# A change to a kernel

A Trainium2 kernel in Tile. Each change is traced through the code before it is run; then its result is given, and at the end why.

## The inputs

From the reference program:

~~~python
kernel_name = 'mk_gnn_preln_d2_gnn_r8_89a80f'
~~~

The reference program's inputs, by name, type and shape:

~~~text
x: float32 [6250, 64]
src: int32 [206250]
dst: int32 [206250]
edge_attr_64: float32 [206250, 64]
edge_weight: float32 [206250]
L0_gnn_W1: float32 [128, 64]
L0_gnn_b1: float32 [64]
L0_gnn_W2: float32 [64, 64]
L0_gnn_b2: float32 [64]
L0_gnn_U1: float32 [128, 64]
L0_gnn_c1: float32 [64]
L0_gnn_U2: float32 [64, 64]
L0_gnn_c2: float32 [64]
~~~

## The kernel

This version passes the check below. Parts that the changes do not touch are left out, as marked.

~~~python
from contextlib import ExitStack
import numpy as np
import concourse.bass as bass
from concourse import mybir
from concourse.masks import make_identity
from concourse._compat import with_exitstack
F32 = mybir.dt.float32
BF16 = mybir.dt.bfloat16
F16 = mybir.dt.float16
I16 = mybir.dt.int16
I32 = mybir.dt.int32
AF = mybir.ActivationFunctionType
ALU = mybir.AluOpType
AX = mybir.AxisListType
PSUM = bass.MemoryType.PSUM
DRAM = bass.MemoryType.DRAM
P = 128
D = 64
W = 64
CT = 16
HC = CT // 2
SC = 4 * CT
# ... lines 23 to 32 stand in the diff
CF = 2
TR = 11
GBUF = 5
FILL = 2
SLICE = 5
HP = 800
GB = (4, 4, 8, 8, 8, 8)
EQ = 231
A_END = 0.84
SINGLE = 3
QC = 4 * BC
UC = 64
# ... lines 45 to 47 left out
class Dims:
    def __init__(self, n, e):
        self.n, self.e = n, e
        self.nb = -(-n // P)
        self.np_ = self.nb * P
        self.t = -(-e // P)
        self.nch = -(-(self.t + 2) // CT)
        self.tp = self.nch * CT
        self.nsc = -(-self.tp // SC)
        self.ep = self.tp * P
        self.nchunk = -(-self.np_ // BC)
        self.out_shape = (2 * D, (self.nchunk + 1) // 2, BC)
        self.banks, b = [], 0
        for k in (4, 2, 1):
            while b + k <= self.nb - (SINGLE if k > 1 else 0):
                self.banks.append((b, k))
# ... lines 64 to 66 left out
        self.bank_of = np.repeat(np.arange(self.nbank), [n for _, n in self.banks])
        self.npair = self.np_ // 2
        c = (np.arange(self.tp) + 0.5) * P * n / e
        self.ws = np.clip(np.round((c - W / 2) / 2) * 2, 0, self.np_ - W).astype(np.int64)
# ... lines 71 to 74 left out
def host_inputs(x, src, dst, edge_attr_64, edge_weight, dm):
# ... lines 76 to 92 left out
    return {
# ... lines 94 to 103 left out
        "dst_r": np.ascontiguousarray(np.concatenate([runs(dq), np.append(runs(dq)[1:, 0], dq[-1:])[:, None]], 1)),
# ... lines 105 to 110 left out
def gnn(ctx: ExitStack, tc, dm: Dims, a, out):
    nc = tc.nc
    NB, NPD, TP, NCH, NCK, NPR = dm.nb, dm.np_, dm.tp, dm.nch, dm.nchunk, dm.npair
    BANKS = dm.banks
    NPB = -(-NPR // P)
    NU = NPD // UC
    UPC = BC // UC
    cp = ctx.enter_context(tc.tile_pool(name="cp", bufs=1))
    dr = ctx.enter_context(tc.tile_pool(name="dr", bufs=1, space=DRAM))
    st = ctx.enter_context(tc.tile_pool(name="st", bufs=2))
    ident = cp.tile([P, P], F32, name="ident")
    make_identity(nc, ident)
    iot_i = cp.tile([P, P], I32, name="iot_i")
    nc.gpsimd.iota(iot_i, pattern=[[1, P]], base=0, channel_multiplier=0)
    pb98_i = cp.tile([P, NPB], I32, name="pb98_i")
    nc.gpsimd.iota(pb98_i, pattern=[[2 * NB * P, NPB]], base=0, channel_multiplier=2 * NB)
    cmp_i = cp.tile([P, NB], I32, name="cmp_i")
    nc.gpsimd.iota(cmp_i, pattern=[[P, NB]], base=0, channel_multiplier=1)
    iot = cp.tile([P, P], F32, name="iot")
    ident16 = cp.tile([P, P], F16, name="ident16")
    iot4 = cp.tile([P, P, 4], F16, name="iot4")
    iev4 = cp.tile([P, W // 2, 4], F16, name="iev4")
    ones = cp.tile([P, 1], F32, name="ones")
    nc.gpsimd.memset(ones, 1.0)
    ones16 = cp.tile([P, 1], F16, name="ones16")
    nc.gpsimd.memset(ones16, 1.0)
    pb98 = cp.tile([P, NPB], F32, name="pb98")
# ... lines 138 to 143 stand in the diff
    wb = cp.tile([D + 1, D], F32, name="wb")
# ... lines 145 to 158 stand in the diff
    etab = dr.tile([dm.ep, 3], F32, name="etab")
    JS = NB - SINGLE
    adr = [dr.tile([dm.cols(k) // UC, P, JS, UC], F32, name=f"adr{k}") for k in range(NCK)]
    asd = [dr.tile([P, SINGLE, min(QC, NPD - q)], F32, name=f"asd{q}") for q in range(0, NPD, QC)]
    def gather(to, table, idx):
        nc.gpsimd.indirect_dma_start(
            out=to, out_offset=None, in_=table, in_offset=bass.IndirectOffsetOnAxis(ap=idx, axis=0)
        )
    gp = ctx.enter_context(tc.tile_pool(name="gp", bufs=GBUF))
    ip = ctx.enter_context(tc.tile_pool(name="ip", bufs=2))
    srcs = {}
    def load_src(k):
        if k < dm.nsc:
            srcs[k] = ip.tile([P, SC], I32, tag="src", name="src")
            nc.scalar.dma_start(srcs[k], a["src_c"][k])
    def gathers(c):
        if c == 0:
            load_src(0)
# ... lines 177 to 185 stand in the diff
    for first, end, step in OFFS:
        for c in range(max(8, int(first * NCH)), int(end * NCH) - 1, step):
            lead[c] = min(step, c - offs[-1]) if offs else step
            offs.append(c)
    gs = {c: gathers(c) for c in range(raw)}
    def half(k):
        return slice((k % 2) * D, (k % 2) * D + D)
    def layer_norm(x, k, tag, pool, sq_tag):
        s = st.tile([P, k], F32, tag=f"{tag}s", name=f"{tag}s", bufs=3)
        nc.vector.tensor_reduce(s, x, axis=AX.X, op=ALU.add)
        nc.vector.tensor_scalar(s, s, -1.0 / D, None, op0=ALU.mult)
        nc.vector.tensor_tensor(x, x, s[:, :, None].to_broadcast([P, k, D]), op=ALU.add)
        yield
        sq = pool.tile([P, k, D], F32, tag=sq_tag, name="lnsq")
        nc.scalar.activation(sq, x, AF.Square)
        yield
        ve = st.tile([P, k], F32, tag=f"{tag}ve", name=f"{tag}ve")
        nc.vector.tensor_reduce(ve, sq, axis=AX.X, op=ALU.add)
        nc.vector.tensor_scalar(ve, ve, 1.0 / D, EPS, op0=ALU.mult, op1=ALU.add)
        yield
        sd = st.tile([P, k], F32, tag=f"{tag}sd", name=f"{tag}sd")
        nc.scalar.activation(sd, ve, AF.Sqrt)
        yield
        r = root_end(k, tag, ve, sd)
        nc.vector.scalar_tensor_tensor(
            x, x, 0.0, r[:, :, None].to_broadcast([P, k, D]), op0=ALU.max, op1=ALU.mult
        )
    def root_end(k, tag, ve, sd):
        r = st.tile([P, k], F32, tag=f"{tag}r", name=f"{tag}r")
        nc.vector.reciprocal(r, sd)
        q = st.tile([P, k], F32, tag=f"{tag}q", name=f"{tag}q")
        nc.vector.tensor_tensor(q, r, r, op=ALU.mult)
        nc.vector.tensor_tensor(q, q, ve, op=ALU.mult)
        nc.vector.tensor_scalar(q, q, -0.5, 1.5, op0=ALU.mult, op1=ALU.add)
        nc.vector.tensor_tensor(r, r, q, op=ALU.mult)
        return r
    def rstd_of(mv, k, tag):
        ve = st.tile([P, k], F32, tag=f"{tag}ve", name=f"{tag}ve")
        nc.vector.tensor_scalar(ve, mv[:, :, 1], EPS, None, op0=ALU.add)
        sd = st.tile([P, k], F32, tag=f"{tag}sd", name=f"{tag}sd")
        nc.scalar.activation(sd, ve, AF.Sqrt)
        return lambda: rstd_end(mv, k, tag, ve, sd)
    def rstd_end(mv, k, tag, ve, sd):
        r = root_end(k, tag, ve, sd)
        nm = st.tile([P, k], F32, tag=f"{tag}nm", name=f"{tag}nm")
        nc.vector.scalar_tensor_tensor(nm, mv[:, :, 0], -1.0, r, op0=ALU.mult, op1=ALU.mult)
        return r, nm
    def stats(mv, s, tag):
        bs = st.tile([P, 6], F32, tag=f"{tag}bs", name=f"{tag}bs", bufs=4)
        nc.vector.bn_stats(bs, s)
        nc.vector.bn_aggr(mv, bs)
    def update_loads(k, pool):
        b0, nb = BANKS[k]
        n0, nk = b0 * P, nb * P
        hb = pool.tile([D, BC], F32, tag="hb", name="hb", bufs=1)
        q0, q1 = b0 // 2 * P, -(-(b0 + nb) // 2) * P
        for r in range(2):
            if nb > 1 or b0 % 2 == r:
                nc.sync.dma_start(
                    hb[:, :nk].rearrange("d (q r n) -> d q r n", r=min(2, nb), n=P)[:, :, r if nb > 1 else 0, :],
                    htd[half(r), q0:q1].rearrange("d (q n) -> d q n", n=P),
                )
# ... lines 248 to 259 stand in the diff
            nc.tensor.matmul(
                pn[:, i * D : (i + 1) * D], gt[:, i * P : (i + 1) * P], u2c, start=True, stop=True
            )
        xs = xb[:, :nb, :]
        nc.vector.tensor_tensor(xs, pn[:, : nb * D].rearrange("p (b d) -> p b d", d=D), xs, op=ALU.add)
        mv = st.tile([P, nb, 2], F32, tag="umv", name="umv")
        for i in range(nb):
            stats(mv[:, i, :], xs[:, i, :], "u")
        rs = rstd_of(mv, nb, "u")
        r, nm = rs()
        for i in range(nb):
# ... lines 271 to 277 stand in the diff
        tc.tile_pool(name="pre", bufs=2) as pre,
        tc.tile_pool(name="prep", bufs=2, space=PSUM) as prep,
        tc.manual_schedule(engines={mybir.EngineType.DVE, mybir.EngineType.Activation, mybir.EngineType.PE}),
    ):
        x_nm = pre.tile([P, NB, D], F32, name="x_nm", bufs=1)
        groups = []
        for n in GB + (NB,):
            g0 = groups[-1][1] if groups else 0
            if g0 < NB:
                groups.append((g0, min(NB, g0 + n)))
        w1a, w1b = (cp.tile([P, P], F32, name=n) for n in ("w1a", "w1b"))
        for w in (w1a, w1b):
            nc.vector.memset(w, 0.0)
        warm = st.tile([P, 1], F32, tag="warm", name="warm", bufs=1)
        nc.scalar.activation(warm, ones, AF.Sqrt)
        def load_x(i):
            g0, g1 = groups[i]
            (nc.scalar if i % 2 else nc.sync).dma_start(x_nm[:, g0:g1, :], a["xb"][:, g0:g1, :])
        for i in range(len(groups)):
            load_x(i)
        for h in range(2):
# ... lines 299 to 304 stand in the diff
        nc.scalar.dma_start(wst, a["ws"].to_broadcast([P, TP]))
        for h in range(2):
            nc.sync.dma_start(w1b[half(h), half(h)], a["w1"][D : 2 * D])
        u1a = cp.tile([D, D], F32, name="u1a")
        nc.sync.dma_start(u1a, a["u1"][0:D])
        u1b = cp.tile([D, D], F32, name="u1b")
        nc.sync.dma_start(u1b, a["u1"][D : 2 * D])
        u2c = cp.tile([D + 1, D], F32, name="u2c")
        nc.sync.dma_start(u2c[:D], a["u2"])
        nc.sync.dma_start(u2c[D : D + 1], a["c2"])
        w2t = cp.tile([D, D + 1], F32, name="w2t")
        nc.sync.dma_start(w2t[:, :D], a["w2t"])
        nc.sync.dma_start(w2t[:, D : D + 1], a["b2"])
        c1 = cp.tile([D, 1], F32, name="c1")
# ... lines 319 to 323 left out
        def transpose(k):
            pt = prep.tile([P, BC], F32, tag="pt", name="pt", bufs=3)
            hb = hbs[k] = pre.tile([P, BC], F32, tag="hb", name="hb", bufs=3)
            for i, (b, n) in enumerate(pairs(k)):
                nc.tensor.transpose(
                    pt[: n * D, i * P : (i + 1) * P], x_nm[:, b : b + n, :].rearrange("p b d -> p (b d)"), ident
                )
            for n in (2, 1):
                js = [i for i, q in enumerate(pairs(k)) if q[1] == n]
                if js:
                    to = slice(js[0] * P, (js[-1] + 1) * P)
                    nc.scalar.copy(hb[: n * D, to], pt[: n * D, to])
                    nc.sync.dma_start(htd[: n * D, k * BC + to.start : k * BC + to.stop], hb[: n * D, to])
        def table(k):
            n8 = min(NB, 8 * k + 8) - 8 * k
            hb = hbs.pop(k)
            pp = prep.tile([P, 8, D], F32, tag="pp", name="pp")
            for i, (b, n) in enumerate(pairs(k)):
                nc.tensor.matmul(
                    pp[:, 2 * i : 2 * i + n, :],
                    hb[: n * D, i * P : (i + 1) * P],
                    w1a[: n * D, : n * D],
                    start=True,
                    stop=True,
                )
            tb = pre.tile([P, 8, D], F32, tag="tb", name="tb", bufs=3)
            nc.vector.tensor_tensor(
                tb[:, :n8, :], pp[:, :n8, :], b1b[:, None, :].to_broadcast([P, n8, D]), op=ALU.add
            )
# ... lines 353 to 358 stand in the diff
        for i in range(len(groups) + 3):
            step(i)
            step(i)
            step(i - 1)
            step(i - 1)
            step(i - 2)
# ... lines 365 to 370 left out
        assert kp == NK8
        nc.vector.tensor_copy(iot, iot_i)
        nc.vector.tensor_tensor(dsr16, di, wst, op=ALU.subtract)
        nc.vector.tensor_copy(iot4, iot[:, :, None].to_broadcast([P, P, 4]))
        nc.vector.tensor_scalar(iev4, iot4[:, : W // 2, :], 2.0, None, op0=ALU.mult)
        nc.vector.tensor_copy(ident16, ident)
        nc.vector.tensor_copy(pb98, pb98_i)
        nc.vector.tensor_copy(cmp16, cmp_i[:, :, None].to_broadcast([P, NB, 4]))
# ... lines 379 to 387 stand in the diff
            nc.vector.tensor_reduce(f1, v, axis=AX.X, op=red)
            nc.vector.tensor_scalar(fl[:, j : j + 1], f1, lim, None, op0=op)
        flag(0, dsr16, ALU.min, ALU.is_lt, 0.0)
        flag(1, dsr16, ALU.max, ALU.is_ge, float(W))
    def edge_tables(pool):
        nq = -(-TP // EQ)
        mm = pool.tile([P, 3, nq], F32, tag="mm", name="mm", bufs=1)
        for q in range(nq):
            x0, x1 = q * EQ, min(TP, (q + 1) * EQ)
            n = x1 - x0
            t = pool.tile([P, 8 * EQ + 1], F32, tag="ar", name="et")
# ... lines 399 to 402 left out
            nc.scalar.dma_start(dri, a["dst_r"][:, x0 : x1 + 1])
            nc.scalar.dma_start(sri, a["src_r"][:, x0:x1])
            nc.scalar.dma_start(wri, a["w_r"][:, x0:x1])
            nc.vector.tensor_scalar(hi, sri, 7, None, op0=ALU.arith_shift_right)
            nc.vector.scalar_tensor_tensor(e3[:, :, 1], dri[:, :n], float(NB), hi, op0=ALU.mult, op1=ALU.add)
            nc.vector.tensor_scalar(lo, sri, 127, None, op0=ALU.bitwise_and)
            nc.scalar.copy(e3[:, :, 0], lo)
            nc.vector.tensor_scalar(e3[:, :, 2], wri, WMAX, -WMAX, op0=ALU.min, op1=ALU.max)
            nc.sync.dma_start(etab.rearrange("(p t) c -> p t c", p=P)[:, x0:x1, :], e3)
            nc.vector.tensor_tensor(hi, dri[:, 1:], dri[:, :n], op=ALU.subtract)
            nc.vector.tensor_reduce(mm[:, 0, q : q + 1], hi, axis=AX.X, op=ALU.min)
            nc.vector.tensor_reduce(mm[:, 1, q : q + 1], wri, axis=AX.X, op=ALU.min)
            nc.vector.tensor_reduce(mm[:, 2, q : q + 1], wri, axis=AX.X, op=ALU.max)
        for j, (red, op, lim) in enumerate(
            ((ALU.min, ALU.is_lt, 0.0), (ALU.min, ALU.is_le, -WMAX), (ALU.max, ALU.is_ge, WMAX))
        ):
            f2 = pool.tile([P, 1], F32, tag="f2", name="f2")
            nc.vector.tensor_reduce(f2, mm[:, j, :], axis=AX.X, op=red)
            nc.vector.tensor_scalar(fl[:, 2 + j : 3 + j], f2, lim, None, op0=op)
    def windows(t, starts, unit):
        s, w = int(dm.ws[t]) // unit, W // unit
        res = []
        for k in range(len(starts) - 1):
            x0, x1 = max(s, starts[k]), min(s + w, starts[k + 1])
            if x0 < x1:
                res.append((k, x0 - starts[k], x1 - starts[k], x0 - s))
        return res
    nwin, pwin = {}, {}
    last = {}
    node_starts = [b0 * P for b0, _ in BANKS] + [NPD]
    pair_starts = list(range(0, NPR, BC)) + [NPR]
    for t in range(TP):
        nwin[t] = windows(t, node_starts, 1)
        for k, x0, x1, o in windows(t, pair_starts, 2):
            pwin.setdefault(k, []).append((t, x0, x1, o))
        for k, *_ in nwin[t]:
            last[k] = t
    with ExitStack() as fs:
        pool = lambda n, b, **k: fs.enter_context(tc.tile_pool(name=n, bufs=b, **k))
        ep = pool("ep", 4)
        op = pool("op", 2)
        og = pool("og", 2)
        late = ExitStack()
        ar = late.enter_context(tc.tile_pool(name="ar", bufs=AR))
        pp, lp, sg = (late.enter_context(tc.tile_pool(name=n, bufs=2)) for n in ("ppp", "lp", "sg"))
        psq = pool("psq", 1, space=PSUM)
        psg = pool("psg", 1, space=PSUM)
        psa = pool("psa", 2, space=PSUM)
# ... lines 451 to 469 stand in the diff
            ps = psd.tile([P, BC], F32, tag="pd", name="pr")
            groups = {}
            for t, *rest in pwin[k]:
                groups.setdefault(t // (4 * CT), []).append((t, *rest))
# ... lines 474 to 480 stand in the diff
                    .rearrange("p (q i) -> p q i", i=4)[:, :, None, :]
                    .to_broadcast([P, n // 4, W // 2, 4]),
                    iev4[:, None, :, :].to_broadcast([P, n // 4, W // 2, 4]),
                    op=ALU.is_lt,
                )
                for t, x0, x1, o in ws:
                    j = t - g * 4 * CT
                    nc.tensor.matmul(
                        ps[0:1, x0:x1],
                        ones16,
                        cm[:, j // 4, o : o + x1 - x0, j % 4],
                        start=new,
                        stop=True,
                        skip_group_check=True,
                    )
                    new = False
            bs = pp.tile([1, BC], F32, tag="bs", name="bs", bufs=1)
            nc.sync.dma_start(bs[:, :n_], a["base"][:, BC * k : BC * k + n_])
            nc.vector.tensor_tensor(bs[:, :n_], ps[0:1, :n_], bs[:, :n_], op=ALU.add)
            pc = psw.tile([P, BC], F32, tag="pw", name="pc")
            for i in range(-(-n_ // P)):
                m = min(P, n_ - i * P)
                nc.tensor.matmul(pc[:m, i : i + 1], bs[:, i * P : i * P + m], ones[0:1], start=True, stop=True)
                b = k * BC // P + i
                nc.vector.tensor_scalar(
# ... lines 506 to 511 stand in the diff
            gather(pg[:m].rearrange("p e c -> p (e c)"), etab, rpi[:m, b : b + 1])
            ets[b] = pg
        def pair_block(b):
            m = min(P, NPR - b * P)
            pg = ets[b]
            p16 = pp.tile([P, 4, P], F16, tag="p16", name="p16")
            nc.vector.tensor_copy(p16[:m, 0, :], pg[:m, :, 0])
            nc.vector.tensor_scalar(
                p16[:m, 1, :], pg[:m, :, 1], pb98[:m, b : b + 1], 2000.0, op0=ALU.subtract, op1=ALU.min
            )
            nc.vector.tensor_scalar(p16[:m, 2, :], pg[:m, :, 2], WS, None, op0=ALU.mult)
# ... lines 523 to 530 stand in the diff
                nc.tensor.transpose(pt[:, s, :m], p16[:m, s, :], ident16[:m, :m])
            et = pp.tile([P, 4, P], F16, tag="et", name="et")
            nc.scalar.copy(et[:, :, :m], pt[:, :, :m])
            ets[b] = et
        done_banks = 0
        avail = {}
# ... lines 537 to 546 left out
        def batch(u, h):
# ... lines 548 to 555 left out
            lt = lp.tile([P, 4, P, 4], F16, tag="lt", name="lt")
            nc.vector.tensor_tensor(
                lt,
                iot4[:, None, :, :].to_broadcast([P, 4, P, 4]),
                sl[0].to_broadcast([P, 4, P, 4]),
# ... lines 561 to 563 left out
            hk = lp.tile(hsh, F16, tag="hk", name="hk", bufs=1)
            nc.vector.tensor_tensor(
                hk, iot4[:, None, : 2 * NB, :].to_broadcast(hsh), sl[1].to_broadcast(hsh), op=ALU.is_equal
# ... lines 567 to 572 left out
            for q in range(4):
                fill(FILL)
                ps = psw.tile([P, NB, 8], F32, tag="pw", name="pw")
                for i in range(4):
                    to = ps[:, :, 2 * i : 2 * i + 2].rearrange("p h d -> p d h")
                    for s, w in enumerate(wh):
                        nc.tensor.matmul(
# ... lines 580 to 584 left out
                            skip_group_check=True,
# ... lines 586 to 599 left out
        def direct(u):
# ... lines 601 to 603 left out
            if nj:
# ... lines 605 to 609 left out
                to = outt[half(c), c // 2, ul * UC : (ul + 1) * UC]
# ... lines 611 to 625 left out
        def load(item, v):
            b, parts = item
            j0, nj = BANKS[b]
            for cs in parts:
                t = (tail or ar).tile([P, 4 * UPC, UC], F32, tag="ar", name="ar")
# ... lines 631 to 637 left out
                if b >= dm.single:
                    q, x = divmod(cs[0] * BC, QC)
# ... lines 640 to 642 left out
                if cs is not parts[-1]:
                    yield
        def take_load(it):
            v = {}
            loads.append(load(it, v))
            loaded.append((it, v))
        def dense(item, v):
            b, parts = item
            j0, nj = BANKS[b]
            for p in sorted({c // 2 for cs in parts for c in cs}):
                two = [c for cs in parts for c in cs if c // 2 == p]
                pd = psd.tile([P, BC], F32, tag="pd", name="pd")
                for j in range(nj):
                    for c in two:
                        n = dm.cols(c)
                        nc.tensor.matmul(
                            pd[half(c), :n], h2[:, j0 + j, :], v[c][:, :, j, :], start=j == 0, stop=j == nj - 1
                        )
                    yield
                if len(two) == 2 and dm.cols(two[1]) == BC:
                    to = outt[:, two[0] // 2, :]
                    nc.vector.tensor_tensor(to, pd, to, op=ALU.add)
                else:
                    for c in two:
                        to = outt[half(c), c // 2, : dm.cols(c)]
                        nc.vector.tensor_tensor(to, pd[half(c), : dm.cols(c)], to, op=ALU.add)
        def finish(k, ac):
            nonlocal done_banks
# ... lines 671 to 678 stand in the diff
            for i in range(nb):
                nc.tensor.matmul(pd[half(c), i * P : (i + 1) * P], xb[:, i, :], ident, start=True, stop=True)
            done_banks = k + 1
            if not tail:
                queue.extend((k, c) for c in stored if avail[c] <= k < dm.single)
            to = outt[half(c), c // 2, o : o + nk]
            nc.vector.tensor_tensor(to, pd[half(c), :nk], to, op=ALU.add)
        def raw_rows(gh):
            for _ in layer_norm(gh, HC, "r", ar, "ar"):
                pass
            to = ar.tile([P, HC // 2 * P], F32, tag="ar", name="rawt")
            pt = psw.tile([P, BC], F32, tag="pw", name="pt")
            for i in range(HC // 2):
# ... lines 692 to 698 stand in the diff
        NPK = -(-NPR // BC)
        loads = []
        def tiles_of(c, h):
            n = max(0, min(HC, dm.t - c * CT - h * HC))
            return n, (n - OFF if c in offs and h == 1 else n)
        def load_ea(c, h):
            if c < NCH:
                n = HC // 2 * P
                eas[c, h] = ep.tile([P, n], F32, tag="ea", name="ea")
                i = nc.sync.dma_start(eas[c, h], a["ea_t"][c, :, h * n : (h + 1) * n]).ins
                with tc.issue_after(i):
                    some_loads((TL + h) // 2 if tail else 1)
        def q_products(c, h):
            n, ng = tiles_of(c, h)
            if not n:
# ... lines 714 to 763 stand in the diff
                    )
        k32s = {}
        def load_keys(c):
            n = OFF * P
            e0 = ((c + 1) * CT - OFF) * P
            k32s[c] = og.tile([P, n], I32, tag="k32", name="k32", bufs=1)
            nc.sync.dma_start(
                k32s[c], a["src_r"].rearrange("p t -> (p t)")[None, e0 : e0 + n].to_broadcast([P, n])
            )
        def product_gather(c):
            n = OFF * P
            k32 = k32s.pop(c)
            k16 = og.tile([P, n], I16, tag="k16", name="k16", bufs=1)
            nc.scalar.copy(k16, k32)
            kq = k16.rearrange("p (q i) -> p q i", i=4)[:, None, :, :]
            ps = psg.tile([P, n], F32, tag="pg", name="pgt")
            parts = list(range(0, NB, HG))
            for q, b0 in enumerate(parts):
                m = min(HG, NB - b0)
                sh = [P, m, n // 4, 4]
                o = og.tile([P, HG, n // 4, 4], F16, tag="ohg", name="ohg")
                if (q + 1) * NACT // len(parts) > q * NACT // len(parts):
                    sq = og.tile([P, HG, n], BF16, tag="sq", name="sq", bufs=1)
                    for i in range(m):
                        nc.scalar.activation(sq[:, i, :], k16, AF.Square, bias=cneg[:, b0 + i : b0 + i + 1])
                    nc.scalar.activation(
                        o[:, :m].rearrange("p m q i -> p m (q i)"), sq[:, :m, :], AF.Relu, bias=ones, scale=-1.0
                    )
                else:
                    nc.vector.tensor_tensor(
                        o[:, :m], kq.to_broadcast(sh), cmp16[:, b0 : b0 + m, None, :].to_broadcast(sh), op=ALU.is_equal
                    )
                for i in range(m):
                    nc.tensor.matmul(
                        ps,
                        tab16[:, b0 + i].rearrange("p s d -> p (s d)"),
# ... lines 800 to 804 left out
            g = og.tile([P, n], F32, tag="gtt", name="gtt", bufs=1)
# ... lines 806 to 852 left out
        fin = set()
        load_ea(0, 0)
        load_ea(0, 1)
        for c in range(NCH):
            units = list(range(upto[c - 1] if c else 0, upto[c]))
            if c >= raw:
                gs[c] = gathers(c)
            with tc.high_priority(offset=HP):
# ... lines 861 to 866 left out
                for k in sorted(acc):
                    assert len(acc) <= 2
                    if last[k] < (c + 1) * CT or c == NCH - 1:
                        finish(k, acc.pop(k))
# ... lines 871 to 874 left out
            if c == 0:
                edge_tables(ar)
# ... lines 877 to 879 left out
            for u in units:
                if u % 4 == 0:
                    pair_block(u // 4)
                batch(u, 0)
                batch(u, 1)
                store(u)
                fill(100)
                fills.append(direct(u))
            while gathered < min(NPB, 4 * min(c + 1, NPK)) and 4 * (gathered - 1) <= upto[c]:
# ... lines 889 to 895 stand in the diff
                    pace = -(-NPS // lead[o])
            advance_products(pace)
            for o in offs:
                if c + 1 + lead[o] == o:
                    load_keys(o)
            for h in range(2):
                load_ea(c + 1, h)
            for k in range(len(BANKS)):
                if k >= done_banks and k not in fin and last[k] < (c + 2) * CT and len(uloads) < 2:
                    uloads[k] = update_loads(k, op)
                    fin.add(k)
# ... lines 907 to 923 left out
    with ExitStack() as ss:
        sp = ss.enter_context(tc.tile_pool(name="sp", bufs=1))
        psg = ss.enter_context(tc.tile_pool(name="psg", bufs=2, space=PSUM))
        pss = ss.enter_context(tc.tile_pool(name="pss", bufs=2, space=PSUM))
        f1 = sp.tile([P, 1], F32, name="f1")
        nc.vector.tensor_reduce(f1, fl, axis=AX.X, op=ALU.add)
# ... lines 930 to 936 stand in the diff
            bas_i = sp.tile([P, NB], I32, name="bas_i")
            nc.gpsimd.iota(bas_i, pattern=[[P, NB]], base=0, channel_multiplier=0)
            bas = sp.tile([P, NB], F32, name="bas")
            nc.vector.tensor_copy(bas, bas_i)
            dst_i = sp.tile([P, TP], I32, name="dst_i")
            nc.sync.dma_start(dst_i, a["dst_t"])
            w_f = sp.tile([P, TP], F32, name="w_f")
            nc.sync.dma_start(w_f, a["w_t"])
            src_i = sp.tile([P, dm.nsc, SC], I32, name="src_i")
            nc.sync.dma_start(src_i, a["src_c"].rearrange("s p t -> p s t"))
            src_i = src_i.rearrange("p s t -> p (s t)")
            def one(first, cols, i, ea):
                r = sp.tile([P, D + 1], F32, tag="r", name="r")
                nc.vector.memset(r[:, D : D + 1], 1.0)
                g = sp.tile([P, D], F32, tag="sg", name="sg")
                gather(g, tab if first else tab2, cols["ic"][:, i : i + 1])
                if first:
                    pq = pss.tile([P, BC], F32, tag="pd", name="pq")
# ... lines 955 to 961 stand in the diff
                db = sp.tile([P, NB], F32, tag="db", name="db")
                nc.vector.tensor_tensor(db, cols["dc"][:, i : i + 1].to_broadcast([P, NB]), bas, op=ALU.subtract)
                for b0 in range(0, NB, BG):
                    b1 = min(NB, b0 + BG)
                    oh = sp.tile([P, BG, P], F32, tag="soh", name="soh", bufs=2)
                    nc.vector.tensor_tensor(
                        oh[:, : b1 - b0],
                        db[:, b0:b1, None].to_broadcast([P, b1 - b0, P]),
                        iot[:, None, :].to_broadcast([P, b1 - b0, P]),
# ... lines 971 to 973 left out
                    for b in range(b0, b1):
                        nc.tensor.matmul(pg[:, b - b0, :], oh[:, b - b0, :], r, start=True, stop=True)
                    nc.vector.tensor_tensor(agg[:, b0:b1, :], pg[:, : b1 - b0, :], agg[:, b0:b1, :], op=ALU.add)
            def slow(first):
                nc.vector.memset(agg, 0.0)
                with tc.For_i(0, TP, CT) as t0:
                    ea = None
                    if first:
                        ea = sp.tile([P, HC * P], F32, tag="sea", name="sea")
                        nc.sync.dma_start(ea, a["ea_t"].rearrange("c f e -> (c f) e")[bass.ds(t0 * (P // CT), P), :])
                    cols = {}
                    for nm, dt, v in (("ic", I32, src_i), ("dc", F32, dst_i), ("wc", F32, w_f)):
                        cols[nm] = sp.tile([P, CT], dt, tag=nm, name=nm)
                        nc.vector.tensor_copy(cols[nm], v[:, bass.ds(t0, CT)])
                    for i in range(CT):
                        one(first, cols, i, ea)
                for k, (b0, nb) in enumerate(BANKS):
                    n0, nk = b0 * P, nb * P
                    hb, xb = update_loads(k, sp)
                    if not first:
                        nc.sync.dma_start(
                            xb[:, :nb, :], xtab[n0 : n0 + nk, :].rearrange("(b p) d -> p b d", p=P)
                        )
                        ab = agg[:, b0 : b0 + nb, :D]
                        nc.vector.tensor_tensor(ab, ab, xb[:, :nb, :], op=ALU.add)
                    pt = psg.tile([P, BC], F32, tag="pg", name="pt")
                    for i in range(nb):
                        nc.tensor.transpose(pt[: D + 1, i * P : (i + 1) * P], agg[:, b0 + i, :], ident)
# ... lines 1002 to 1008 stand in the diff
            slow(True)
            slow(False)
def arrays_of(inputs, dm):
    f = lambda k: np.ascontiguousarray(inputs[k])
    arrays = host_inputs(f("x"), f("src"), f("dst"), f("edge_attr_64"), f("edge_weight"), dm)
    arrays["w1"] = f("L0_gnn_W1")
    arrays["w2t"] = np.ascontiguousarray(f("L0_gnn_W2").T)
# ... lines 1016 to 1022 left out
def nodes_of(o, dm):
    o = o.reshape(2, D, -1, BC).transpose(2, 0, 3, 1).reshape(-1, D)
# ... lines 1025 to 1031 left out
    dm = Dims(n, inputs["src"].shape[0])
# ... lines 1033 to 1043 left out
~~~

## The check

Each version is built for the chip and then run in the instruction-level simulator with its race detector on. The run must end, and the outputs must be finite and agree with the reference within bounds. A version can fail by a data race, a semaphore race, a deadlock, NaN or inf, wrong values, a read of memory that it has not written, or a refusal by the build. The simulator fills memory that was never written with NaN and refuses most reads of bytes that still belong to an earlier tile. Tile gives a tile its slot at its first write; tiles of one tag take their slots in the order in which the code first writes them, while other ready work may be reordered; a deadlock over slots is found when the kernel is built.

## Change 1, to the kernel above

~~~diff
--- before.py
+++ after.py
@@ -23,10 +23,14 @@
 RAW = 3
 BC = 512
 HG = 3
+LOV = 0
+RTS = 3
 OFF = 4
 OFFS = ((0.12, 1.0, 6),)
 NACT = 5
-PMAX = 60000.0
+RS = 2.0**7
+RMAX = 60000.0
+HI = 1.0 - 2.0**-11
 AR = 4
 TL = 4
 LAG = 5
@@ -138,6 +142,12 @@
     cmp16 = cp.tile([P, NB, 4], I16, name="cmp16")
     cneg = cp.tile([P, NB], F32, name="cneg")
     two_i = cp.tile([P, D], F32, name="two_i")
+    minus16 = cp.tile([P, P], F16, name="minus16")
+    onesr = cp.tile([1, P], F32, name="onesr")
+    nc.gpsimd.memset(onesr, 1.0)
+    degs = cp.tile([P, NPB, 3], F32, name="degs")
+    wb2 = cp.tile([P, D], F32, name="wb2")
+    bub = cp.tile([P, D], F32, name="bub")
     dsr16 = cp.tile([P, TP], F16, name="dsr16")
     outt = cp.tile([P, (NCK + 1) // 2, BC], F32, name="outt")
     h2 = cp.tile([P, NB, D], F32, name="h2")
@@ -145,14 +155,11 @@
     gt = cp.tile([D + 1, BC], F32, name="gt")
     nc.gpsimd.memset(gt[D : D + 1], 1.0)
     bad_i = cp.tile([1, 1], I32, name="bad_i")
-    fl = cp.tile([P, 9 + NPB], F32, name="fl")
+    fl = cp.tile([P, 6 + NPB + len(BANKS)], F32, name="fl")
     nc.gpsimd.memset(fl, 0.0)
-    rts = []
-    for j in range(3):
-        r = cp.tile([P, HC, D + 1], F32, name=f"rt{j}")
-        nc.gpsimd.memset(r[:, :, D : D + 1], 1.0)
-        rts.append(r)
+    rts = [cp.tile([P, HC, 2, D], F16, name=f"rt{j}") for j in range(RTS)]
     tab = dr.tile([NPD, D], F32, name="tab")
+    tabs = dr.tile([NPD, 2 * D], F16, name="tabs")
     tab2 = dr.tile([NPD, D], F32, name="tab2")
     xtab = dr.tile([NPD, D], F32, name="xtab")
     htd = dr.tile([P, -(-NB // 2) * P], F32, name="htd")
@@ -177,9 +184,11 @@
         if c * CT % SC == CT:
             load_src(c * CT // SC + 1)
         g = gp.tile([P, CT, D], F32, tag="g", name="g")
+        if c >= raw:
+            g = g.bitcast(F16)
         for i in range(min(CT - OFF if c in offs else CT, dm.t - c * CT)):
             t = c * CT + i
-            gather(g[:, i, :], a["x"] if c < raw else tab, srcs[t // SC][:, t % SC : t % SC + 1])
+            gather(g[:, i, :], a["x"] if c < raw else tabs, srcs[t // SC][:, t % SC : t % SC + 1])
         return g
     raw = min(RAW, dm.t // CT)
     offs, lead = [], {}
@@ -248,12 +257,27 @@
         xb = pool.tile([P, 4, D], F32, tag="xb", name="xb")
         nc.sync.dma_start(xb[:, :nb, :], a["xb"][:, b0 : b0 + nb, :])
         return hb, xb
-    def update(k, aggt, hb, xb, psp, slow=False):
+    def update(k, aggt, hb, xb, psp, fast=True):
         b0, nb = BANKS[k]
         n0, nk = b0 * P, nb * P
         ps = psp.tile([P, BC], F32, tag="pd", name="pu")
-        nc.tensor.matmul(ps[:D, :nk], wb, aggt, start=True, stop=False)
-        nc.tensor.matmul(ps[:D, :nk], u1a, hb[:, :nk], start=False, stop=True)
+        nc.tensor.matmul(ps[:D, :nk], wb2 if fast else wb, aggt, start=True, stop=False, skip_group_check=True)
+        for b in range(b0 // 2, (b0 + nb + 1) // 2) if fast else ():
+            p0, p1 = max(0, n0 // 2 - b * P), min(P, (n0 + nk) // 2 - b * P)
+            to = ps[:D, :nk].rearrange("f (p d) -> f p d", d=2)
+            q = b * P + p0 - n0 // 2
+            for d in range(2):
+                db = st.tile([P, D], F32, tag="db", name="db")
+                nc.scalar.activation(db, bub, AF.Copy, scale=degs[:, b, 1 + d : 2 + d])
+                nc.tensor.matmul(
+                    to[:, q : q + p1 - p0, d],
+                    db,
+                    ident[:, p0:p1],
+                    start=False,
+                    stop=False,
+                    skip_group_check=True,
+                )
+        nc.tensor.matmul(ps[:D, :nk], u1a, hb[:, :nk], start=False, stop=True, skip_group_check=True)
         nc.scalar.activation(gt[:D, :nk], ps[:D, :nk], AF.Relu, bias=c1)
         pn = psp.tile([P, BC], F32, tag="pd", name="pn")
         for i in range(nb):
@@ -271,7 +295,7 @@
             nc.scalar.activation(
                 h2[:, b0 + i, :], xs[:, i, :], AF.Relu, bias=nm[:, i : i + 1], scale=r[:, i : i + 1]
             )
-        if slow:
+        if not fast:
             for to, v in ((tab2, h2[:, b0 : b0 + nb, :]), (xtab, xs)):
                 nc.sync.dma_start(to[n0 : n0 + nk, :].rearrange("(b p) d -> p b d", p=P), v)
     with (
@@ -299,6 +323,7 @@
             nc.sync.dma_start(w1a[half(h), half(h)], a["w1"][0:D])
         b1b = cp.tile([P, D], F32, name="b1b")
         nc.sync.dma_start(b1b, a["b1"].to_broadcast([P, D]))
+        b1r = cp.tile([1, HC, D], F32, name="b1r")
         di = pre.tile([P, TP], I32, name="di", bufs=1)
         nc.scalar.dma_start(di, a["dst_t"])
         wst = pre.tile([P, TP], F32, name="wst", bufs=1)
@@ -353,6 +378,15 @@
             nc.sync.dma_start(
                 tab[8 * k * P : (8 * k + n8) * P, :].rearrange("(b p) d -> p b d", p=P), tb[:, :n8, :]
             )
+            t2 = pre.tile([P, 8, 2, D], F16, tag="t2", name="t2", bufs=3)
+            nc.scalar.activation(t2[:, :n8, 0, :], tb[:, :n8, :], AF.Copy, scale=RS)
+            nc.vector.scalar_tensor_tensor(
+                t2[:, :n8, 1, :], tb[:, :n8, :], RS, t2[:, :n8, 0, :], op0=ALU.mult, op1=ALU.subtract
+            )
+            nc.sync.dma_start(
+                tabs[8 * k * P : (8 * k + n8) * P, :].rearrange("(b p) d -> p b d", p=P),
+                t2[:, :n8].rearrange("p b s d -> p b (s d)"),
+            )
         lns = [layer_norm(x_nm[:, g0:g1, :], g1 - g0, f"l{i}", pre, "lnsq") for i, (g0, g1) in enumerate(groups)]
         step = lambda i: next(lns[i], None) if 0 <= i < len(lns) else None
         kt = kp = 0
@@ -379,9 +413,17 @@
         nc.vector.tensor_scalar(cneg, cmp_i, -1.0, None, op0=ALU.mult)
         for h in range(2):
             nc.vector.tensor_copy(two_i[half(h), :], ident[half(h), half(h)])
-        psw = prep.tile([D + 1, D], F32, name="psw", bufs=1)
-        nc.tensor.matmul(psw, w2t, u1b, start=True, stop=True)
-        nc.vector.tensor_copy(wb, psw)
+        nc.vector.tensor_scalar(minus16, ident, -1.0, None, op0=ALU.mult)
+        nc.vector.tensor_scalar(w1b, w1b, RS, None, op0=ALU.mult)
+        nc.vector.tensor_scalar(b1r, b1b[0:1, None, :].to_broadcast([1, HC, D]), RS, None, op0=ALU.mult)
+        psw = prep.tile([P, 3, D], F32, name="psw", bufs=1)
+        nc.tensor.matmul(psw[: D + 1, 0, :], w2t, u1b, start=True, stop=True)
+        nc.vector.tensor_copy(wb, psw[: D + 1, 0, :])
+        for h in range(2):
+            nc.tensor.matmul(psw[half(h), 1, :], w2t[:, :D], u1b, start=True, stop=True)
+        nc.vector.tensor_scalar(wb2, psw[:, 1, :], 1 / RS, None, op0=ALU.mult)
+        nc.tensor.matmul(psw[:, 2, :], w2t[:, D : D + 1].to_broadcast([D, P]), u1b, start=True, stop=True)
+        nc.vector.tensor_copy(bub, psw[:, 2, :])
         nc.vector.memset(outt, 0.0)
         f1 = pre.tile([P, 1], F32, name="f1", bufs=1)
         def flag(j, v, red, op, lim):
@@ -451,19 +493,19 @@
         psw = pool("psw", 2, space=PSUM)
         psd = pool("psd", 2, space=PSUM)
         tab16 = og.tile([P, NB, 2, D], F16, name="tab16", bufs=1)
-        def split_table():
-            for q, b0 in enumerate(range(0, NB, 32)):
+        def load_table():
+            for b0 in range(0, NB, 32):
                 n = min(32, NB - b0)
-                t = ar.tile([P, 32, D], F32, tag="ar", name="tbl")[:, :n, :]
-                nc.sync.dma_start(t, tab[b0 * P : (b0 + n) * P, :].rearrange("(b p) d -> p b d", p=P))
-                for j, (red, op, lim) in enumerate(((ALU.min, ALU.is_le, -PMAX), (ALU.max, ALU.is_ge, PMAX))):
-                    f1 = og.tile([P, 1], F32, tag="f1", name="f1")
-                    nc.vector.tensor_reduce(f1, t, axis=AX.XY, op=red)
-                    nc.vector.tensor_scalar(fl[:, 5 + 2 * q + j : 6 + 2 * q + j], f1, lim, None, op0=op)
-                nc.vector.tensor_scalar(t, t, PMAX, -PMAX, op0=ALU.min, op1=ALU.max)
-                t16 = tab16[:, b0 : b0 + n]
-                nc.scalar.copy(t16[:, :, 0, :], t)
-                nc.vector.tensor_tensor(t16[:, :, 1, :], t, t16[:, :, 0, :], op=ALU.subtract)
+                t16 = tab16[:, b0 : b0 + n].rearrange("p b s d -> p b (s d)")
+                nc.sync.dma_start(t16, tabs[b0 * P : (b0 + n) * P, :].rearrange("(b p) d -> p b d", p=P))
+                yield
+        def table_range():
+            t = ar.tile([P, 32 * D], F32, tag="ar", name="sqs").bitcast(BF16)
+            f1 = og.tile([P, 1], F32, tag="f1", name="f1")
+            nc.scalar.activation(
+                t[:, : NB * D].rearrange("p (b d) -> p b d", d=D), tab16[:, :, 0, :], AF.Square, accum_out=f1
+            )
+            nc.vector.tensor_scalar(fl[:, 5:6], f1, RMAX * RMAX, None, op0=ALU.is_gt)
         rpi = cp.tile([P, NPB], I32, name="rpi")
         def row_starts(k):
             n_ = min(BC, NPR - BC * k)
@@ -474,7 +516,8 @@
             new = True
             for g, ws in groups.items():
                 n = min(4 * CT, TP - g * 4 * CT)
-                cm = op.tile([P, CT, W // 2, 4], F16, tag="oh", name="cm")
+                cm = ar.tile([P, 32 * D], F32, tag="ar", name="cm").bitcast(F16)
+                cm = cm.rearrange("p (q w i) -> p q w i", w=W // 2, i=4)
                 nc.vector.tensor_tensor(
                     cm[:, : n // 4],
                     dsr16[:, g * 4 * CT : g * 4 * CT + n]
@@ -506,6 +549,7 @@
                     rpi[:m, b : b + 1], pc[:m, i : i + 1], float(dm.ep - P), 0.0, op0=ALU.min, op1=ALU.max
                 )
         ets = {}
+        degrees = set()
         def pair_gather(b):
             m = min(P, NPR - b * P)
             pg = pp.tile([P, P, 3], F32, tag="pg", name="pg")
@@ -523,8 +567,21 @@
             nc.vector.scalar_tensor_tensor(
                 p16[:m, 3, :], pg[:m, :, 2], WS, p16[:m, 2, :], op0=ALU.mult, op1=ALU.subtract
             )
+            kc = pp.tile([P, P], F16, tag="kc", name="kc")
+            for d in range(2):
+                nc.vector.tensor_scalar(
+                    kc[:m],
+                    p16[:m, 1, :],
+                    float(NB * (2 - d)),
+                    None,
+                    op0=ALU.is_lt,
+                    op1=ALU.add,
+                    accum_out=degs[:m, b, d : d + 1],
+                )
+            nc.vector.tensor_tensor(degs[:m, b, 2:3], degs[:m, b, 0:1], degs[:m, b, 1:2], op=ALU.subtract)
+            degrees.add(b)
             nc.vector.tensor_scalar(
-                fl[:m, 9 + b : 10 + b], p16[:m, 1, P - 1 : P], float(2 * NB), None, op0=ALU.is_lt
+                fl[:m, 6 + b : 7 + b], p16[:m, 1, P - 1 : P], float(2 * NB), None, op0=ALU.is_lt
             )
             pt = psw.tile([P, 4, P], F16, tag="pw", name="pt16")
             for s in range(4):
@@ -671,8 +728,17 @@
             b0, nb = BANKS[k]
             nk = nb * P
             hb, xb = uloads.pop(k)
-            ag = op.tile([D + 1, BC], F32, tag="ag", name="ag", bufs=1)
-            nc.scalar.copy(ag[:, :nk], ac[: D + 1, :nk])
+            assert all(b in degrees for b in range(b0 // 2, (b0 + nb + 1) // 2))
+            ag = op.tile([P, BC], F32, tag="ag", name="ag", bufs=1)
+            nc.scalar.copy(ag[:, :nk], ac[:, :nk])
+            ok = op.tile([P, BC], BF16, tag="ok", name="ok", bufs=1)
+            fn = st.tile([P, 1], F32, tag="fn", name="fn")
+            nc.vector.tensor_scalar(
+                ok[:, :nk], ag[:, :nk], RMAX, None, op0=ALU.is_le, op1=ALU.add, accum_out=fn
+            )
+            nc.vector.tensor_scalar(
+                fl[:, 6 + NPB + k : 7 + NPB + k], fn, float(nk), None, op0=ALU.is_lt
+            )
             update(k, ag[:, :nk], hb, xb, psd)
             c, o = divmod(b0 * P, BC)
             pd = psd.tile([P, BC], F32, tag="pd", name="pd")
@@ -692,7 +758,7 @@
                 nc.tensor.transpose(
                     pt[:, i * P : (i + 1) * P], gh[:, 2 * i : 2 * i + 2, :].rearrange("p t d -> p (t d)"), ident
                 )
-            nc.scalar.copy(to, pt)
+            nc.scalar.activation(to, pt, AF.Copy, scale=RS)
             return to
         gtt = {}
         acc, uloads, eas, ohs, pqs = {}, {}, {}, {}, {}
@@ -714,50 +780,65 @@
                 return
             while ng < n and c not in gtt:
                 advance_products(1)
-            rt_ = raw_rows(gs[c][:, h * HC : h * HC + n, :]) if c < raw else None
+            gh = gs[c][:, h * HC : h * HC + n] if c < raw else gs[c][:, h * HC : h * HC + ng]
+            rt_ = raw_rows(gh) if c < raw else None
             pq = pqs[c, h] = psq.tile([P, HC, D], F32, tag="pq", name="pq")
+            def mm(to, l, r_, start=False):
+                nc.tensor.matmul(to, l, r_, start=start, stop=True, skip_group_check=True)
             for i in range(-(-n // 2)):
-                to = pq[:, 2 * i : 2 * i + 2, :]
-                nc.tensor.matmul(to, eas[c, h][:, i * P : (i + 1) * P], w1b, start=True, stop=c >= raw, skip_group_check=2 * i >= ng)
+                mm(pq[:, 2 * i : 2 * i + 2, :], eas[c, h][:, i * P : (i + 1) * P], w1b, True)
                 if c < raw:
-                    nc.tensor.matmul(to, rt_[:, i * P : (i + 1) * P], w1a, start=False, stop=True)
+                    mm(pq[:, 2 * i : 2 * i + 2, :], rt_[:, i * P : (i + 1) * P], w1a)
                 for j in range(2 * i, 2 * i + 2) if 2 * i >= ng else ():
                     o = (j - ng) * P
-                    nc.tensor.matmul(pq[:, j, :], gtt[c][:, o : o + P], two_i, start=False, stop=True, skip_group_check=True)
+                    mm(pq[:, j, :], gtt[c][:, o : o + P], two_i)
+            if c < raw:
+                mm(pq[:, :n, :], onesr, b1r[:, :n, :])
+            else:
+                for s in range(2):
+                    mm(pq[:, :ng, :], ident16, gh[:, :, s * D : (s + 1) * D])
         def messages(c, h):
             n, ng = tiles_of(c, h)
             if not n:
                 return
-            gh = gs[c][:, h * HC : h * HC + n, :]
             pq = pqs.pop((c, h))
             r = rts[(2 * c + h) % len(rts)]
-            add = b1b[:, None, :].to_broadcast([P, n, D]) if c < raw else gh[:, :ng]
-            nc.vector.tensor_tensor(gh[:, :ng], pq[:, :ng], add, op=ALU.add)
-            nc.scalar.activation(r[:, :ng, :D], gh[:, :ng], AF.Relu)
-            if ng < n:
-                nc.scalar.activation(r[:, ng:n, :D], pq[:, ng:n], AF.Relu)
+            if LOV and (2 * c + h) % LOV == 0:
+                nc.scalar.activation(r[:, :n, 0, :], pq[:, :n], AF.Relu)
+                nc.vector.scalar_tensor_tensor(
+                    r[:, :n, 1, :], pq[:, :n], 0.0, r[:, :n, 0, :], op0=ALU.max, op1=ALU.subtract
+                )
+            else:
+                nc.scalar.activation(r[:, :n, 0, :], pq[:, :n], AF.Relu, scale=HI)
+                nc.tensor.matmul(
+                    pq[:, :n], minus16, r[:, :n, 0, :], start=False, stop=True, skip_group_check=True
+                )
+                nc.scalar.activation(r[:, :n, 1, :], pq[:, :n], AF.Relu)
         def one_hots(c):
-            nt = min(CT, dm.t - c * CT)
-            ohs[c] = op.tile([P, CT, W], F32, tag="oh", name="oh")
+            nq = -(-min(CT, dm.t - c * CT) // 4)
+            ohs[c] = op.tile([P, CT // 4, W, 4], F16, tag="oh", name="oh")
+            sh = [P, nq, W, 4]
             nc.vector.tensor_tensor(
-                ohs[c][:, :nt],
-                dsr16[:, c * CT : c * CT + nt, None].to_broadcast([P, nt, W]),
-                iot[:, None, :W].to_broadcast([P, nt, W]),
+                ohs[c][:, :nq],
+                dsr16[:, c * CT : c * CT + 4 * nq]
+                .rearrange("p (q i) -> p q i", i=4)[:, :, None, :]
+                .to_broadcast(sh),
+                iot4[:, None, :W, :].to_broadcast(sh),
                 op=ALU.is_equal,
             )
         def sums(c, h):
             n, _ = tiles_of(c, h)
             r = rts[(2 * c + h) % len(rts)]
             for i in range(n):
-                t = c * CT + h * HC + i
-                for k, x0, x1, o in nwin[t]:
+                j = h * HC + i
+                for k, x0, x1, o in nwin[c * CT + j]:
                     new = k not in acc
                     if new:
                         acc[k] = psa.tile([P, BC], F32, tag="acc", name="acc")
                     nc.tensor.matmul(
-                        acc[k][: D + 1, x0:x1],
-                        r[:, i, :],
-                        ohs[c][:, h * HC + i, o : o + x1 - x0],
+                        acc[k][:, x0:x1],
+                        r[:, i].rearrange("p s d -> p (s d)"),
+                        ohs[c][:, j // 4, o : o + x1 - x0, j % 4],
                         start=new,
                         stop=True,
                         skip_group_check=True,
@@ -889,7 +970,9 @@
                 pair_gather(gathered)
                 gathered += 1
             if offs and c == max(0, offs[0] - lead[offs[0]] - 3):
-                split_table()
+                for _ in load_table():
+                    pass
+                table_range()
             for o in offs:
                 if c + lead[o] == o:
                     pgs.append(product_gather(o))
@@ -930,7 +1013,7 @@
         pb = pss.tile([P, BC], F32, tag="pd", name="pb")
         nc.tensor.matmul(pb[0:1, 0:1], f1, ones, start=True, stop=True)
         nc.vector.tensor_copy(bad_i, pb[0:1, 0:1])
-        bad = nc.values_load(bad_i[0:1, 0:1], min_val=0, max_val=P * (9 + NPB))
+        bad = nc.values_load(bad_i[0:1, 0:1], min_val=0, max_val=P * (6 + NPB + len(BANKS)))
         with tc.If(bad != 0):
             agg = sp.tile([P, NB, D + 1], F32, name="agg")
             BG = 7
@@ -955,7 +1038,7 @@
                     nc.tensor.matmul(
                         pq[:, :D], ea[half(i), i // 2 * P : i // 2 * P + P], w1b[half(i), half(i)], start=True, stop=True
                     )
-                    nc.vector.tensor_tensor(g, pq[:, :D], g, op=ALU.add)
+                    nc.vector.scalar_tensor_tensor(g, pq[:, :D], 1 / RS, g, op0=ALU.mult, op1=ALU.add)
                     nc.scalar.activation(r[:, :D], g, AF.Relu)
                 else:
                     nc.vector.tensor_tensor(r[:, :D], g, cols["wc"][:, i : i + 1].to_broadcast([P, D]), op=ALU.mult)
@@ -1002,7 +1085,7 @@
                     ag = sp.tile([D + 1, BC], F32, tag="sag", name="sag")
                     nc.vector.tensor_copy(ag[:, :nk], pt[: D + 1, :nk])
                     if first:
-                        update(k, ag[:, :nk], hb, xb, pss, slow=True)
+                        update(k, ag[:, :nk], hb, xb, pss, fast=False)
                     else:
                         k_, o = divmod(n0, BC)
                         nc.sync.dma_start(out[half(k_), k_ // 2, o : o + nk], ag[:D, :nk])
~~~

### Trace

1. Hunks in diff order.
 - Constants: `PMAX` goes; `RS`, `RMAX`, `HI`, `LOV=0`, `RTS=3` come in.
 - Pool `cp` gains `minus16`, `onesr`, `degs`, `wb2`, `bub`. `fl` is resized, `rts` becomes fp16 `[P, HC, 2, D]`, and DRAM gains `tabs`.
 - `gathers`: from chunk `raw` on, `g` is viewed as F16 and reads `tabs`.
 - `update`: lhsT `wb2`, degree matmuls through tag `db`, flag `fast`.
 - Prologue: `b1r`, tile `t2` and the store to `tabs`; `psw` becomes `[P,3,D]`; `w1b` is scaled.
 - `split_table` becomes `load_table` plus `table_range`; `cm` moves to tag `ar`.
 - `pair_block` writes `degs` with `accum_out`.
 - `finish` copies 128 rows and adds a range flag.
 - `raw_rows`, `q_products`, `messages`, `one_hots`, `sums`: split fp16 rows, PSUM accumulation in `pq`, fp16 one-hots.
 - Fallback: `values_load` bound, `1 / RS`, `fast=False`.

2. Sizes. `cp.tile` `pb98` is filled from an iota with `channel_multiplier=2 * NB`, and its name fits NB = 49. The removed `fl` width `9 + NPB` with columns `5 + 2 * q + j` means two table pieces of 32, so 32 < NB <= 64, which agrees. `pairs(k)` with `for n in (2, 1)` also provides for an odd NB. With 49: NPD = 6272, NPR = 3136, NPB = 25. `BANKS` holds eleven fours (0..43), one two (44), and singles at 46, 47, 48. That makes 15 banks.

3. `fl` has 6 + 25 + 15 = 46 columns. Columns 0 to 4 are the old flags, 5 is `table_range`, `6 + b` reaches 30, and `6 + NPB + k` runs 31 to 45. All fit, and `nc.gpsimd.memset(fl, 0.0)` covers partial rows. Closed.

4. `psw` is 3·64·4 = 768 bytes, within a bank. Each product into it is one start=True matmul. Such a start clears bits but not data, and nothing accumulates there afterwards. `wb2` rows 0–63 and 64–127 are both filled by `half(h)`; `bub` gets all 128 rows through the broadcast stationary operand. Closed.

5. Scaling. `t2` holds RS·tb and its remainder, `w1b` and `b1r` are multiplied by RS, and `raw_rows` copies with `scale=RS`. `wb2` divides by RS, as does `one`. `tab16` comes from `tabs`, so `gtt` is scaled too. Consistent.

6. `table_range`: the bitcast `ar` tile has 4096 bf16 elements and 49·64 = 3136 are used. `cm` needs 16·32·4 = 2048 fp16 of 4096, but its rearranged first axis is 32 while only `: n // 4`, at most 16, is used. Both are in bounds.

7. `gathers`: the F16 view of `[P,16,64]` F32 is `[P,16,128]`, and a row of `tabs` is 128 halves. Shapes agree.

8. `pair_block` writes `degs`. For b = 0, m = min(128, 3136) = 128: `accum_out=degs[:m, b, d : d + 1]` writes columns 0 and 1, and the subtraction writes column 2, on all partitions. For b = 12, m = 128. For b = 24, m = 3136 − 3072 = 64: only partitions 0–63 of `degs[:, 24, :]` are written. Does anything else fill the rest? The tile is created by `degs = cp.tile([P, NPB, 3], F32, name="degs")`; the memset beside it is for `onesr`. The name is new in the diff, so no unchanged line can write it. Partitions 64–127 of block 24 are never written.

9. Who reads them? In `update`, bank 0 takes b = 0 and 1, which are whole. Bank b0 = 44, nb = 2 takes b = 22, also whole. Bank b0 = 48, nb = 1: `range(24, 25)`, p0 = 0, p1 = min(128, 64) = 64, q = 0. The slice limits only `ident[:, p0:p1]`, which is `[128, 64]`. The scale is `degs[:, b, 1 + d : 2 + d]`, all 128 partitions, on `nc.scalar.activation(db, bub, AF.Copy, ...)`. Rows 64–127 of `db` are therefore bub times NaN. The contraction runs over all 128 rows, and zeros in `ident` rows 64–127 do not remove them, since 0·NaN is NaN. All 128 columns of `ps` (d = 0 and 1) become NaN. This holds on every schedule.

10. Does it travel on? `ps` goes to `gt` through Relu, then `pn`, `xs` and `h2[:, 48, :]`. A Relu rule for NaN might stop it, since each function has its own special result, but `db` and `ps` already hold NaN on the way. `degs` is the one tile of its tag in `cp`, a `bufs=1` pool that is opened first and stays open to the end, so these bytes belong to no earlier tile; the never-written fill is NaN.

11. `q_products`, accumulation order. `pq` is `[P,8,64]` F32 = 2 KiB, one bank. For i = 0: `mm(pq[:, 0:2], ..., w1b, True)`. For i = 1, 2, 3 the same with start=True. The Trainium skill's PSUM page says a first matmul clears the written bits of the whole 2 KiB bank in the quadrants it writes. So after i = 3 only columns 384–511 have bits set. Formerly each pair ended before the next start, so this did no harm.

12. Now the trailing `mm(pq[:, :n, :], onesr, b1r[:, :n, :])` or the two `ident16` products use start=False over all columns. In slots 0–5 the bits are clear, so the first of them overwrites the edge product instead of adding. For c >= raw with h = 1 and c in `offs`, slots 4 and 5 also lose their bits, and `minus16` later overwrites them. The `sums` code itself depends on a bank-wide clear: `start=new` once, then other windows overwrite. This is a second fault, giving finite wrong messages.

13. `one_hots`: nq = 4 for a full chunk, `[P,4,64,4]` fp16 matches `[:, j // 4, o : ..., j % 4]` in `sums`. `r[:, i]` as 128 columns fills 128 rows of `acc`, and `ag` copies all of them. Shapes close.

14. `finish` asserts that the blocks are in `degrees`. The pacing `upto` is left out, so that order is undecided and not counted.

15. Ranking. Step 12 shows only when values are compared with the reference. Step 9 yields NaN inside the run, in the last bank's `db` and `ps`, on every schedule, and non-finite data is met before a comparison. The forecast is NaN from the unwritten half of `degs[:, 24, :]`, with wrong values behind it.

Verdict before the run: it produces NaN or inf (chance of passing: 4 in 100).

### Result

The version read memory that it had not written, or went out of bounds.

~~~text
RuntimeError: Attempt to read data for sbuf tensor degs_89 (id: 22) accessed memory that's partially uninitialized
~~~

## Trying a fix

Step 9: `degs_89` is `degs`, whose partitions 64–127 of block 24 are read unwritten; zeroing the tile supplies them. Step 12's fault is separate: each `w1b` product clears the bank's bits, so only i == 0 may start. The message's id 22 adds nothing.

~~~diff
--- before.py
+++ after.py
@@ -147,4 +147,5 @@
     nc.gpsimd.memset(onesr, 1.0)
     degs = cp.tile([P, NPB, 3], F32, name="degs")
+    nc.gpsimd.memset(degs, 0.0)
     wb2 = cp.tile([P, D], F32, name="wb2")
     bub = cp.tile([P, D], F32, name="bub")
@@ -787,5 +788,5 @@
                 nc.tensor.matmul(to, l, r_, start=start, stop=True, skip_group_check=True)
             for i in range(-(-n // 2)):
-                mm(pq[:, 2 * i : 2 * i + 2, :], eas[c, h][:, i * P : (i + 1) * P], w1b, True)
+                mm(pq[:, 2 * i : 2 * i + 2, :], eas[c, h][:, i * P : (i + 1) * P], w1b, i == 0)
                 if c < raw:
                     mm(pq[:, 2 * i : 2 * i + 2, :], rt_[:, i * P : (i + 1) * P], w1a)
~~~

The memset makes rows 64–127 of the last `db` zero, and they meet zeros of `ident`. In `pq`, the first product clears the bank; later slots are overwritten once and then accumulate, so the bias, gathered and `minus16` products add. No tile or slot is added. The remaining risk is a fault that the stopped run hid, in values or in left-out lines such as the fallback. Chance of passing: 84 in 100.

The patched version passed the check.

The run confirms that the two edits together pass, without a run on a chip. The memset cures the refused read by defining rows whose product is exactly zero. No run tested `i == 0` alone; it rests on the bank rule. Nothing of the change is given up. Another place to mend is `update`, where `bub`, the scale, `db` and the rows of `ident` could all stop at the last block's valid partitions.

## Why change 1 failed

A read of SBUF that was never written can be refused, even if zeros in the other matmul operand would meet it; that a version can fail by such a read comes from the check's description. Before the change no partly filled operand stood here: degrees came from the column of ones in `rts`, set by `nc.gpsimd.memset(r[:, :, D : D + 1], 1.0)`, and the bias row of `wb` used them.

The second rule is from the Trainium skill's PSUM page: a starting matmul clears written bits over the whole bank in its quadrants, and a later matmul without start overwrites where a bit is clear. Before the change each pair's sum was complete before the next start, so cleared bits cost nothing.

Harm from `degs` on a chip is unclear: finite leftovers would be multiplied by zeros of `ident` and add nothing, while leftover NaN or inf could spoil the sum.

The trace in hindsight. The trace reached the cause but forecast the wrong outcome: the run stopped at the read. Steps 8 and 9 decided it. Step 15 is false in "non-finite data is met before a comparison" as the first event; the refused read of `degs` comes earlier. For the same reason the NaN that steps 9 and 10 carry into `db` and `ps` was never produced in the run.

Step 12 is false in "over all columns": the `ident16` products cover `:ng`, 4 of 8 slots when c is in `offs` and h is 1. Step 2 took NB = 49 from a name; the result fits an odd NB without proving 49. Step 14 left the order of the blocks open; the version was built and run, so its assertion held.

The second fault of steps 11 and 12 follows from the PSUM page, but no run showed it alone. The patched version removes it with `i == 0`, one bank clear per `pq`.

To carry over. When a change adds a per-partition operand filled only on `[:m]`, check that each reader also stops at m, or that the remaining rows are set first. Zeros in the other matmul operand do not excuse the earlier read.
